# Adaptive-layernorm transformer block with causal attention and routed experts

A Trainium2 kernel in Tile, and a series of changes to it. Each change is traced through the code, then its result is given.

The kernel takes 8192 tokens in 16 chunks of 512 and runs attention for eight head pairs per chunk, one pair per step of the loop over `s`. A `table` deals the norm, residual and routing portions of the chunks out to those steps. Query, key, value and weighted-sum products go into PSUM banks that `mm_bank` hands out in turn over three tags, and the output projection adds into `po`; in `step_in_quarters` each product is made in two parts, one on each half of the 128 partition rows, kept apart by waits through a `nc.sync.nop()`. Normalised chunks are turned by a store to a DRAM tile `hd`, block loads into `hb` and a VectorE transpose, and after the loop the routed rows go through the experts. Tile derives the semaphores from the tiles that each instruction reads and writes, and a tile waits for its slot until the earlier tile in that slot is released.

## The inputs

The reference program's inputs, by name, type and shape:

~~~text
L0_attn_x: float32 [32, 256, 128]
L0_attn_W_qkv: float32 [3072, 128]
L0_attn_b_qkv: float32 [3072]
L0_attn_W_o: float32 [128, 1024]
L0_attn_b_o: float32 [128]
L0_ffn_gate_weight: float32 [32, 128]
L0_ffn_gate_bias: float32 [32]
L0_ffn_w_gate: float32 [32, 128, 64]
L0_ffn_w_up: float32 [32, 128, 64]
L0_ffn_w_down: float32 [32, 64, 128]
L0_ffn_shared_w_gate: float32 [128, 64]
L0_ffn_shared_w_up: float32 [128, 64]
L0_ffn_shared_w_down: float32 [64, 128]
L0_ffn_anchor_w_gate: float32 [16, 128, 32]
L0_ffn_anchor_w_up: float32 [16, 128, 32]
L0_ffn_anchor_w_down: float32 [16, 32, 128]
L0_c: float32 [32, 128]
L0_wmod: float32 [128, 768]
~~~

## The kernel

This version passes the check below. Parts that the changes do not touch are left out, as marked.

~~~python
from contextlib import ExitStack
import concourse.bass as bass
import concourse.tile as tile
from concourse import mybir
from concourse._compat import with_exitstack
from concourse.masks import make_identity
F32 = mybir.dt.float32
U32 = mybir.dt.uint32
AF = mybir.ActivationFunctionType
ALU = mybir.AluOpType
AX = mybir.AxisListType
PSUM = bass.MemoryType.PSUM
DRAM = bass.MemoryType.DRAM
P = 128
B, S, D = 32, 256, 128
H, DH = 16, 64
E, EI = 32, 64
NG = 4
EPG = E // NG
TOPK = 6
L, LI = 16, 32
SI = 64
CH = 512
NT = CH // P
BPC = CH // S
BLK = 32
NCH = B * S // CH
NP = H // 2
NE = E * EI // P
NA = L * LI // P
LN_EPS = 1e-5
RMS_EPS = 1.1920929e-07
BIG = 1e30
FILL = 2e30
MARK = 3e30
LISTS = 2 * B * S // CH + NG - 1
EARLY = 6
FIRST = 2 * (EARLY + 1) - (NG - 1)
LEVELS = (6, 8, 10, 12, 14, 15)
SPAN = B * S + CH
GW = EPG + L // NG + 1
OWN = 16
ROW = D + (NG - 1) * GW + OWN
NOWHERE = 4.0 * B * S
MAXT = B * S // CH
# ... lines 46 to 69 left out
):
# ... lines 71 to 74 left out
    const = ctx.enter_context(tc.tile_pool(name="const", bufs=1))
    wpool = ctx.enter_context(tc.tile_pool(name="weights", bufs=1))
    keep = ctx.enter_context(tc.tile_pool(name="keep", bufs=1))
    dram = ctx.enter_context(tc.tile_pool(name="scratch", bufs=1, space=DRAM))
    xin = ctx.enter_context(tc.tile_pool(name="xin", bufs=4))
    nin = ctx.enter_context(tc.tile_pool(name="nin", bufs=1))
    ln = ctx.enter_context(tc.tile_pool(name="ln", bufs=1))
    small = ctx.enter_context(tc.tile_pool(name="small", bufs=2))
    rt = ctx.enter_context(tc.tile_pool(name="route", bufs=1))
    rowp = ctx.enter_context(tc.tile_pool(name="rows", bufs=3))
    until_experts = ctx.enter_context(ExitStack())
    early = until_experts.enter_context(tc.tile_pool(name="early", bufs=1))
    def load(name, shape, src, eng, pool=early):
        t = pool.tile(shape, F32, tag=name, name=name)
        eng.dma_start(out=t, in_=src)
        return t
    ct_sb = load("ct_sb", [P, B], c_t, nc.sync)
    x0 = xin.tile([P, NT, D], F32, tag="xt", name="xt_0")
    nc.sync.dma_start(out=x0, in_=x_v[0])
    wmod_sb = early.tile([P, 6 * D], F32, tag="wmod_sb", name="wmod_sb")
    nc.sync.dma_start(out=wmod_sb[:, 0 : 2 * D], in_=wmod[:, 0 : 2 * D])
    bqk_sb = load("bqk_sb", [P, 2, NP], b_qk.rearrange("c p t -> p c t"), nc.scalar)
    wqkv_sb = early.tile([P, 3, H * DH], F32, tag="wqkv_sb", name="wqkv_sb")
    def load_qkv(c0, c1, f0, f1, eng):
        eng.dma_start(
            out=wqkv_sb[:, c0:c1, f0:f1],
            in_=w_qkv[c0:c1, :, f0:f1].rearrange("c m f -> m c f"),
        )
# ... lines 103 to 108 left out
    load_qkv(2, 3, CH, H * DH, nc.sync)
    wo_sb = load("wo_sb", [P, NP, D], w_o.rearrange("(t p) m -> p t m", p=P), nc.sync)
    gw_sb = load("gw_sb", [P, E], gate_w, nc.sync, wpool)
    x1_in = xin.tile([P, NT, D], F32, tag="xt", name="xt_1")
    nc.sync.dma_start(out=x1_in, in_=x_v[1])
    gb_sb = load("gb_sb", [P, E], gate_b.partition_broadcast(P), nc.sync, wpool)
    wd_sb = wpool.tile([P, NE, D], F32, tag="wd_sb", name="wd_sb")
    ad_sb = wpool.tile([P, NA, D], F32, tag="ad_sb", name="ad_sb")
    sg_sb = wpool.tile([P, SI], F32, tag="sg_sb", name="sg_sb")
    su_sb = wpool.tile([P, SI], F32, tag="su_sb", name="su_sb")
    sd_sb = wpool.tile([P, D], F32, tag="sd_sb", name="sd_sb")
    def late_loads():
        for g in range(NG):
            wd_g = w_down[g * EPG * EI : (g + 1) * EPG * EI].rearrange(
                "(e k i) m -> k i e m", e=EPG, i=P // EPG
            )
            for k in range(NE // NG):
                nc.sync.dma_start(out=wd_sb[:, g * (NE // NG) + k, :], in_=wd_g[k])
            nc.sync.dma_start(
                out=ad_sb[:, g, :],
                in_=an_down[g * P : (g + 1) * P].rearrange("(l i) m -> i l m", i=LI),
            )
        nc.sync.dma_start(out=sg_sb, in_=sh_gate)
        nc.sync.dma_start(out=su_sb, in_=sh_up)
        for h in range(P // SI):
            nc.sync.dma_start(out=sd_sb[h * SI : (h + 1) * SI], in_=sh_down)
    ident = const.tile([P, P], F32, tag="ident", name="ident")
    make_identity(nc, ident)
    mask = const.tile([P, 3, P], F32, tag="mask", name="mask")
    nc.gpsimd.memset(mask, 0.0)
    for blk, rows, base in ((0, slice(0, P), 0), (2, slice(0, DH), -DH), (2, slice(DH, P), 0)):
        nc.gpsimd.affine_select(
            out=mask[rows, blk, :],
            in_=mask[rows, blk, :],
            compare_op=ALU.is_ge,
            fill=BIG,
# ... lines 145 to 149 left out
    before = const.tile([P, NG, NG], F32, tag="before", name="before")
# ... lines 151 to 153 left out
    mhalf = const.tile([P, NT], F32, tag="mhalf", name="mhalf")
    nc.gpsimd.memset(mhalf, -0.5)
    behind = const.tile([P, P], F32, tag="behind", name="behind")
# ... lines 157 to 161 left out
    ones = const.tile([P, P], F32, tag="ones", name="ones")
    nc.gpsimd.memset(ones, 1.0)
    first = const.tile([P, 1], F32, tag="first", name="first")
    nc.gpsimd.memset(first, 0.0)
    nc.gpsimd.memset(first[0:1], 1.0)
    row_of = const.tile([P, NT], F32, tag="row_of", name="row_of")
# ... lines 168 to 171 left out
    tile_no = const.tile([P, LISTS, 1], F32, tag="tile_no", name="tile_no")
# ... lines 173 to 176 left out
    fulls = const.tile([P, 1, MAXT + 1], F32, tag="fulls", name="fulls")
# ... lines 178 to 181 left out
    origin = const.tile([P, NG], F32, tag="origin", name="origin")
# ... lines 183 to 186 left out
    rows_d = dram.tile([NG * SPAN + CH, ROW], F32, tag="rows_d", name="rows_d")
    blank = early.tile([P, NT, ROW], F32, tag="blank", name="blank")
# ... lines 189 to 191 left out
    BLANKS = (NG * SPAN + CH) // CH
    def write_blank(i):
        nc.sync.dma_start(
            out=rows_d[i * CH : (i + 1) * CH].rearrange("(p i) f -> p i f", i=NT), in_=blank
        )
    negbq = const.tile([P, NP], F32, tag="negbq", name="negbq")
    mod_dram = dram.tile([B, 6, D], F32, tag="mod_dram", name="mod_dram")
    gate_dram = dram.tile([B, D], F32, tag="gate_dram", name="gate_dram")
    nt_pool = until_experts.enter_context(tc.tile_pool(name="n_t", bufs=2))
    n_0 = nt_pool.tile([P, CH], F32, tag="n_t", name="n_t_0")
    ps_sc = ctx.enter_context(tc.tile_pool(name="ps_sc", bufs=1, space=PSUM))
    turns = [0]
    def score_bank(name, shape=(P, CH)):
        turns[0] += 1
        return ps_sc.tile(list(shape), F32, tag=f"sc{turns[0] % 4}", name=name)
# ... lines 207 to 210 left out
    with tc.tile_pool(name="mod", bufs=1) as mp, tc.tile_pool(
        name="mod_ps", bufs=1, space=PSUM
    ) as mps:
        TPB = NT // BPC
        silb = mp.tile([P, BPC, P], F32, tag="silb", name="silb")
        nc.scalar.activation(silb, ct_sb[:, 0:BPC].unsqueeze(2).to_broadcast([P, BPC, P]), AF.Silu)
        sil = mp.tile([P, B], F32, tag="sil", name="sil")
        nc.scalar.activation(sil, ct_sb, AF.Silu)
        ex0 = mp.tile([P, 1], F32, tag="ex0", name="ex0")
        nc.scalar.activation(ex0, first, AF.Exp)
        pmb = mps.tile([P, BPC, 2, D], F32, tag="pmb", name="pmb")
# ... lines 222 to 226 left out
        pm = mps.tile([B, 2, 4, D], F32, tag="pm", name="pm")
# ... lines 228 to 232 left out
        st0 = mp.tile([P, NT, 6], F32, tag="st0", name="st0")
        mv0 = mp.tile([P, NT, 2], F32, tag="mv0", name="mv0")
# ... lines 235 to 238 left out
        r0, nm0, ss0, rr0 = (
            mp.tile([P, NT], F32, tag=k, name=k) for k in ("r0", "nm0", "ss0", "rr0")
# ... lines 241 to 244 left out
        h0 = mp.tile([P, NT, D], F32, tag="h0", name="h0")
        pt0 = mps.tile([P, CH], F32, tag="pt0", name="pt0")
        for b in range(BPC):
# ... lines 248 to 258 left out
            for i in range(NT)[part]:
                sq0 = mp.tile([P, D], F32, tag="sq0", name=f"sq0_{i}")
# ... lines 261 to 263 left out
        mod = mp.tile([B, 7, D], F32, tag="mod", name="mod_sb")
        nc.vector.tensor_copy(mod[:, 0:3:2, :], pm[:, :, 0, :])
        nc.vector.tensor_scalar_add(mod[:, 1:4:2, :], pm[:, :, 1, :], 1.0)
        g, sgn = (mp.tile([B, 2, D], F32, tag=k, name=k) for k in ("g", "sgn"))
# ... lines 268 to 283 left out
    for c in range(NCH):
        x1_all.append(keep.tile([P, NT, D], F32, tag=f"x1_{c}", name=f"x1_{c}"))
        h2_all.append(keep.tile([P, CH], F32, tag=f"h2_{c}", name=f"h2_{c}"))
    NS = NCH * NP
    LAG = 2
    HALF = NP // 2
    kept = const.tile([P, len(LEVELS), NG], F32, tag="kept", name="kept")
    with ExitStack() as actx:
        qk = until_experts.enter_context(tc.tile_pool(name="qk", bufs=3))
        vp = until_experts.enter_context(tc.tile_pool(name="v", bufs=2))
        st = until_experts.enter_context(tc.tile_pool(name="st", bufs=LAG + 2))
        vsp = until_experts.enter_context(tc.tile_pool(name="vs", bufs=2))
        zp = until_experts.enter_context(tc.tile_pool(name="z", bufs=2))
        hdp = actx.enter_context(tc.tile_pool(name="hd", bufs=2, space=DRAM))
        sp = until_experts.enter_context(tc.tile_pool(name="s", bufs=4 * (LAG + 1)))
        ps_mm = actx.enter_context(tc.tile_pool(name="ps_mm", bufs=1, space=PSUM))
        ps_wo = actx.enter_context(tc.tile_pool(name="ps_wo", bufs=1, space=PSUM))
        turns_mm = [0]
        bank_of = {}
        def mm_bank(name):
            turns_mm[0] += 1
            bank_of[name] = f"mm{turns_mm[0] % 3}"
            return ps_mm.tile([P, CH], F32, tag=bank_of[name], name=name)
        chunk = [{} for _ in range(NCH)]
# ... lines 308 to 310 left out
        def by_batch(row):
            return row.unsqueeze(2).to_broadcast([P, BPC, TPB, D])
        def tokens(t):
            return t.rearrange("p (b i) d -> p b i d", b=BPC)
        def rsqrt(src, eps, name):
            e = small.tile([P, NT], F32, tag="rs_in", name=f"{name}_in")
            nc.gpsimd.tensor_scalar_add(e, src, eps)
            r = small.tile([P, NT], F32, tag="rs_out", name=f"{name}_out")
            nc.gpsimd.tensor_tensor(r, e, mhalf, ALU.pow)
            return r
        def moments(src, name):
            stats = small.tile([P, NT, 6], F32, tag="stats", name=f"{name}_stats")
            for i in range(NT):
                nc.vector.bn_stats(stats[:, i, :], src[:, i, :])
            return stats
        def aggregate(stats, name):
            mv = small.tile([P, NT, 2], F32, tag="mv", name=f"{name}_mv")
            for i in range(NT):
                nc.vector.bn_aggr(mv[:, i, :], stats[:, i, :])
            return mv
        def normalized(src, mv, name):
            r = rsqrt(mv[:, :, 1], LN_EPS, name)
            nm = small.tile([P, NT], F32, tag="nm", name=f"{name}_nm")
            nc.gpsimd.tensor_tensor(nm, mv[:, :, 0], r, ALU.mult)
            nc.gpsimd.tensor_scalar_mul(nm, nm, -1.0)
            xh = ln.tile([P, NT, D], F32, tag=f"xh{name[:3]}", name=f"{name}_xh")
            for i in range(NT):
                nc.gpsimd.tensor_scalar(
                    xh[:, i, :], src[:, i, :], r[:, i : i + 1], nm[:, i : i + 1],
                    ALU.mult, ALU.add,
                )
            return xh
        def modulated(dst, h, mb):
            for out_, op, j in ((h, ALU.mult, 1), (dst, ALU.add, 0)):
                for b in range(BPC):
                    part = slice(b * TPB, (b + 1) * TPB)
                    nc.gpsimd.tensor_tensor(
                        out_[:, part, :], h[:, part, :],
                        mb[:, b, j, :].unsqueeze(1).to_broadcast([P, TPB, D]), op,
                    )
        def load_blocks(dst, rows):
            return [
                nc.sync.dma_start(
                    out=dst[b * BLK : (b + 1) * BLK],
                    in_=rows[:, b * BLK : (b + 1) * BLK].rearrange("(x c) r -> c x r", c=BLK),
                )
                for b in range(P // BLK)
            ]
        def through_dram(src, tag, name):
            hd = hdp.tile([CH, D], F32, tag="hd", name=f"hd_{name}")
            nc.sync.dma_start(out=hd.rearrange("(i p) d -> p i d", p=P), in_=src)
            hb = ln.tile([P, CH // BLK, BLK], F32, tag=tag, name=f"hb_{name}")
            load_blocks(hb, hd)
            return hb.rearrange("p x r -> p (x r)")
        def batch_rows(c, first_row, tag):
            mb = nin.tile([P, BPC, 2, D], F32, tag=tag, name=f"{tag}_{c}")
            nc.sync.dma_start(
                out=mb,
                in_=mod_dram[c * BPC : (c + 1) * BPC, first_row : first_row + 2]
                .partition_broadcast(P),
            )
            return mb
        def load_x(c):
            xt = xin.tile([P, NT, D], F32, tag="xt", name=f"xt_{c}")
            nc.sync.dma_start(out=xt, in_=x_v[c])
            chunk[c].update(x=xt)
        def load_mod1(c):
            chunk[c]["mb"] = batch_rows(c, 0, "mb")
        def norm1_moments(c):
            chunk[c]["st1"] = moments(chunk[c]["x"], f"ln1_{c}")
        def norm1_aggregate(c):
            chunk[c]["mv1"] = aggregate(chunk[c].pop("st1"), f"ln1_{c}")
        def norm1_normalize(c):
            chunk[c]["h"] = normalized(chunk[c]["x"], chunk[c].pop("mv1"), f"ln1_{c}")
        def norm1_modulate(c):
            modulated(chunk[c]["h"], chunk[c]["h"], chunk[c].pop("mb"))
        def norm1_squares(c, half):
            if half == 0:
                chunk[c]["ss"] = small.tile([P, NT], F32, tag="ss", name=f"ss_{c}")
            for i in range(half * NT // 2, (half + 1) * NT // 2):
                sq = ln.tile([P, D], F32, tag="sq", name=f"sq_{c}_{i}")
                nc.scalar.activation(
                    sq, chunk[c]["h"][:, i, :], AF.Square, accum_out=chunk[c]["ss"][:, i : i + 1]
                )
        def norm1_scale(c):
            h = chunk[c]["h"]
            ms = small.tile([P, NT], F32, tag="ms", name=f"ms_{c}")
            nc.gpsimd.tensor_scalar_mul(ms, chunk[c].pop("ss"), 1.0 / D)
            r = rsqrt(ms, RMS_EPS, f"rms_{c}")
            for i in range(NT):
                nc.gpsimd.tensor_scalar_mul(h[:, i, :], h[:, i, :], r[:, i : i + 1])
        def norm1_turn(c):
            n_t = nt_pool.tile([P, CH], F32, tag="n_t", name=f"n_t_{c}")
            nc.vector.transpose(n_t, chunk[c].pop("hb"))
            chunk[c]["n"] = n_t
        def norm1_send(c):
            chunk[c]["hb"] = through_dram(chunk[c].pop("h"), "xhln1", f"ln1_{c}")
        def in_halves(ps, a, b, start=True, stop=True, exchanged=False):
            for h in range(2):
                r = slice(h * DH, (h + 1) * DH)
                to = slice((1 - h) * DH, (2 - h) * DH) if exchanged else r
                nc.tensor.matmul(ps[to], a[:, r], b, start=start, stop=stop)
        def values(h2, i):
            c, j = divmod(h2, 2)
            if i == 0:
                step_of["v", h2] = vp.tile([P, NT, CH], F32, tag="vt", name=f"v_{c}_{j}")
            pv = mm_bank(f"pv_{c}_{j}_{i}")
            in_halves(
                pv, chunk[c]["n"][:, i * P : (i + 1) * P], wqkv_sb[:, 2, j * CH : (j + 1) * CH],
                exchanged=i % 2 == 1,
            )
            return lambda: nc.vector.tensor_add(
                step_of["v", h2][:, i, :], pv, bv_sb[:, j * CH : (j + 1) * CH]
            )
        def query_product(s):
            c, t = divmod(s, NP)
            pq = mm_bank(f"pq_{s}")
            in_halves(pq, wqkv_sb[:, 0, t * P : (t + 1) * P], chunk[c]["n"])
            q = qk.tile([P, CH], F32, tag="q", name=f"q_{s}")
            step_of["q", s] = q
            return lambda: nc.vector.tensor_scalar(
                q, pq, -1.0, negbq[:, t : t + 1], ALU.mult, ALU.add
            )
        def key_product(s):
            c, t = divmod(s, NP)
            pk = mm_bank(f"pk_{s}")
            in_halves(pk, wqkv_sb[:, 1, t * P : (t + 1) * P], chunk[c]["n"])
            k = qk.tile([P, CH], F32, tag="k", name=f"k_{s}")
            step_of["k", s] = k
            return lambda: nc.scalar.activation(
                k, pk, AF.Identity, bias=bqk_sb[:, 1, t : t + 1]
            )
        def score_products(s):
            q, k = step_of.pop(("q", s)), step_of.pop(("k", s))
            ps = []
            for b in range(BPC):
                o = b * S
                pb = score_banks[b]
                for n in range(S // DH):
                    half = (0, 1, 1, 0)[n]
                    for h in range(2):
                        r = slice(h * DH, (h + 1) * DH)
                        nc.tensor.matmul(
                            pb[h][
                                half * DH : (half + 1) * DH,
# ... lines 456 to 466 left out
            step_of["mn", s] = st.tile([P, BPC, 2, 2], F32, tag="mn", name=f"mn_{s}")
            step_of["sm", s] = st.tile([P, BPC, 2, 2], F32, tag="sm", name=f"sm_{s}")
        def lowest(s, b, h):
            ps, mn = step_of["ps", s][b][h], step_of["mn", s]
            e = sp.tile([P, 3 * P], F32, tag="e", name=f"e_{s}_{b}_{h}")
# ... lines 472 to 478 left out
        def exponential(s, b, h):
            e, mn, sm = step_of["e", s][b][h], step_of["mn", s], step_of["sm", s]
            for kb in range(2):
                cols = slice(0, 2 * P) if kb == 0 else slice(2 * P, 3 * P)
                nc.scalar.activation(
                    e[:, cols], e[:, cols], AF.Exp, bias=mn[:, b, kb, h : h + 1], scale=-1.0,
                    accum_out=sm[:, b, kb, h : h + 1],
                )
        def inverse_sums(s):
            sm = step_of.pop(("sm", s))
            rc = st.tile([P, BPC, 2, 2], F32, tag="rc", name=f"rc_{s}")
            nc.vector.reciprocal(
                rc.rearrange("p b k h -> p (b k h)"), sm.rearrange("p b k h -> p (b k h)")
            )
            step_of["rc", s] = rc
        def scaled_values(s):
            c, t = divmod(s, NP)
            vt, rc = step_of["v", s // HALF], step_of.pop(("rc", s))
            vs = vsp.tile([P, BPC * 2, 2, DH], F32, tag="vs", name=f"vs_{s}")
# ... lines 498 to 508 left out
        def weighted_sums(s):
            vs, es = step_of.pop(("vs", s)), step_of.pop(("e", s))
            pav = mm_bank(f"pav_{s}")
            for b in range(BPC):
                o = b * S
                for kb in range(2):
                    for h in range(2):
                        e = es[b][h]
                        nc.tensor.matmul(
                            pav[h * DH : (h + 1) * DH, o + kb * P : o + S],
                            vs[:, 2 * b + kb, h, :],
                            e[:, 0 : 2 * P] if kb == 0 else e[:, 2 * P : 3 * P],
                            start=kb == 0,
                            stop=kb == 1,
                        )
            step_of["pav", s] = pav
        def heads_out(s):
            z = zp.tile([P, CH], F32, tag="z", name=f"z_{s}")
            nc.scalar.copy(z, step_of.pop(("pav", s)))
            step_of["z", s] = z
        def project(s):
            c, t = divmod(s, NP)
            if t == 0:
                chunk[c]["po"] = ps_wo.tile([P, NT, D], F32, tag="po", name=f"po_{c}")
            z = step_of.pop(("z", s))
            for i in range(NT):
                in_halves(
                    chunk[c]["po"][:, i, :], z[:, i * P : (i + 1) * P], wo_sb[:, t, :],
                    start=t == 0 and i == 0, stop=t == NP - 1 and i == NT - 1,
                )
        def part_of(n):
            return slice(n * DH, (n + 1) * DH)
        def wait_for(made, first):
            tc.add_manual_dep(
                made.ins, first.ins.name,
                mybir.DependencyInfo(mybir.DependencyClass.Sync, mybir.DependencyReason.DATA),
                reason="both halves of the rows add to one bank",
            )
        def done(made):
            seen = nc.sync.nop()
            wait_for(seen, made)
            return seen
        def quarters(ps, r, a, b, start, stop, exchanged=False, behind=None):
            for h in range(2):
                made = nc.tensor.matmul(
                    ps[part_of(1 - h if exchanged else h)], a[part_of(r), part_of(h)],
                    b[part_of(r)], start=start, stop=stop,
                )
                if h == 0 and behind is not None:
                    wait_for(made, behind)
            return made
        def sums_of_quarter(s, pav, b, n, start, stop, behind=None):
            r = (0, 1, 1, 0)[n]
            at = n // 2 * P + n * DH
            for h in range(2):
                made = nc.tensor.matmul(
                    pav[part_of(h), b * S + n * DH : (b + 1) * S],
                    step_of["vs", s][part_of(r), 2 * b + n // 2, h, :],
                    step_of["e", s][b][h][part_of(r), at : n // 2 * P + S],
                    start=start, stop=stop,
                )
                if h == 0 and behind is not None:
                    wait_for(made, behind)
            return made
        def step_in_quarters(s):
            w, o = s - LAG, s - LAG - 1
            c, t = divmod(s + 2, NP)
            co, to = divmod(o, NP)
            h2, i = s // HALF + 1, s % HALF
            cv, j = divmod(h2, 2)
            n = chunk[c]["n"]
            nv = chunk[cv]["n"][:, i * P : (i + 1) * P]
            if i == 0:
                step_of["v", h2] = vp.tile([P, NT, CH], F32, tag="vt", name=f"v_{cv}_{j}")
            z = step_of.pop(("z", o))
            qw, kw = (wqkv_sb[:, k, t * P : (t + 1) * P] for k in range(2))
            vw = wqkv_sb[:, 2, j * CH : (j + 1) * CH]
            def output_part(r, k, behind=None):
                return quarters(
                    chunk[co]["po"][:, k, :], r, z[:, k * P : (k + 1) * P], wo_sb[:, to, :],
                    start=to == 0 and r == 1 and k == 0,
                    stop=to == NP - 1 and r == 0 and k == NT - 1, behind=behind,
                )
            if to == 0:
                chunk[co]["po"] = ps_wo.tile([P, NT, D], F32, tag="po", name=f"po_{co}")
            pav = mm_bank(f"pav_{s}")
            sums_of_quarter(w, pav, 0, 0, True, False)
            rest_of_values()
            sums_of_quarter(w, pav, 0, 3, False, False)
            sums_of_quarter(w, pav, 1, 0, False, False)
            output_part(1, 0, behind=later.pop("po", None))
            sums = done(sums_of_quarter(w, pav, 1, 3, False, False))
            pq = mm_bank(f"pq_{s}")
            queries = quarters(pq, 0, qw, n, True, False)
            for x in range(1, NT):
                made = output_part(1, x)
            step_of["pav", w] = pav
            sums_of_quarter(w, pav, 0, 1, False, False, behind=sums)
            pk = mm_bank(f"pk_{s}")
            before_ = done(queries), done(made)
            keys = done(quarters(pk, 0, kw, n, True, False))
            sums_of_quarter(w, pav, 0, 2, False, False)
            sums_of_quarter(w, pav, 1, 1, False, False)
            sums_of_quarter(w, pav, 1, 2, False, True)
            step_of.pop(("vs", w)), step_of.pop(("e", w))
            heads_out(w)
            quarters(pq, 1, qw, n, False, True, behind=before_[0])
            for x in range(NT):
                made = output_part(0, x, behind=None if x else before_[1])
            later["po"] = done(made)
            q, k = (qk.tile([P, CH], F32, tag=x, name=f"{x}_{s + 2}") for x in "qk")
            step_of["q", s + 2], step_of["k", s + 2] = q, k
            later["q"] = lambda: nc.vector.tensor_scalar(
                q, pq, -1.0, negbq[:, t : t + 1], ALU.mult, ALU.add
            )
            quarters(pk, 1, kw, n, False, True, behind=keys)
            later["k"] = lambda: nc.scalar.activation(
                k, pk, AF.Identity, bias=bqk_sb[:, 1, t : t + 1]
            )
            pv = mm_bank(f"pv_{s}")
            values_ = done(quarters(pv, 0, nv, vw, True, False, exchanged=i % 2 == 1))
            def rest():
                quarters(pv, 1, nv, vw, False, True, exchanged=i % 2 == 1, behind=values_)
                later["v"] = lambda: nc.vector.tensor_add(
                    step_of["v", h2][:, i, :], pv, bv_sb[:, j * CH : (j + 1) * CH]
                )
            later["pv"] = rest
        later = {}
        def rest_of_values():
            later.pop("pv", lambda: None)()
        def evict(name):
            later.pop(name, lambda: None)()
        def load_mods(c):
            chunk[c]["mg"] = batch_rows(c, 4, "mg")
            chunk[c]["mb2"] = batch_rows(c, 2, "mb2")
        def rest_bias(c):
            x = tokens(chunk[c]["x"])
            for b in range(BPC):
                nc.gpsimd.tensor_tensor(
                    x[:, b], x[:, b], by_batch(chunk[c]["mg"][:, :, 1, :])[:, b], ALU.add
                )
        def rest_gate(c):
            o_t = ln.tile([P, NT, D], F32, tag="o_t", name=f"o_t_{c}")
# ... lines 652 to 658 left out
        def rest_sum(c):
            nc.vector.tensor_add(x1_all[c], chunk[c].pop("x"), chunk[c].pop("o_t"))
        def norm2_moments(c):
            chunk[c]["st2"] = moments(x1_all[c], f"ln2_{c}")
        def norm2_aggregate(c):
            chunk[c]["mv2"] = aggregate(chunk[c].pop("st2"), f"ln2_{c}")
        def norm2_normalize(c):
            chunk[c]["xh"] = normalized(x1_all[c], chunk[c].pop("mv2"), f"ln2_{c}")
        def norm2_modulate(c):
            rows = rowp.tile([P, NT, ROW], F32, tag="rows", name=f"rows_{c}")
            nc.gpsimd.memset(rows[:, :, D + NG * GW :], 0.0)
            modulated(rows[:, :, 0:D], chunk[c].pop("xh"), chunk[c].pop("mb2"))
            chunk[c]["rows"] = rows
        def norm2_turn(c):
            nc.vector.transpose(h2_all[c], chunk[c].pop("hb2"))
        def norm2_send(c):
            chunk[c]["hb2"] = through_dram(chunk[c]["rows"][:, :, 0:D], "xhln2", f"ln2_{c}")
        def t_(shape, tag, c, dt=F32):
            return rt.tile([P, *shape], dt, tag=tag, name=f"{tag}_{c}")
        def spare(name):
            if "spare" in step_of:
                return step_of["spare"]
            return score_bank(name, (P, P))
        def route_logits(c):
            h2 = h2_all[c]
            pl = spare(f"pl_{c}").rearrange("p (i e) -> p i e", e=E)
            for i in range(NT):
                in_halves(pl[:, i, :], h2[:, i * P : (i + 1) * P], gw_sb)
            th = t_([NT, E], "th", c)
            nc.scalar.activation(th, pl, AF.Tanh, scale=0.5)
            chunk[c]["th"] = th
        def spares(columns):
            return [score_banks[1][r][:, 3 * P : 3 * P + columns] for r in range(2)]
# ... lines 692 to 701 left out
        def both(out_, ps):
            nc.vector.tensor_copy(out_, ps[0])
            nc.vector.tensor_add(out_, out_, ps[1])
        def logits_tanh(c):
            x, th = t_([NT, E], "lg", c), t_([NT, E], "th", c)
            both(x.rearrange("p i e -> p (i e)"), chunk[c].pop("pl"))
            nc.scalar.activation(th, x, AF.Tanh, scale=0.5)
            chunk[c]["th"] = th
        def route_sigmoid(c):
            sig = t_([NT, E], "sig", c)
            nc.vector.tensor_scalar(sig, chunk[c].pop("th"), 0.5, 0.5, ALU.mult, ALU.add)
            chunk[c]["sig"] = sig
# ... lines 714 to 766 left out
        def new_counts(c):
            counts[c] = rt.tile([P, NT + 1, NG], F32, tag="cnt", name=f"cnt_{c}", bufs=2)
            return counts[c]
        def route_counts(c):
            cnt, gm = counts[c], chunk[c]["gm"]
            for i in range(NT):
                nc.gpsimd.tensor_tensor(cnt[:, i + 1, :], cnt[:, i, :], gm[:, i, :], ALU.add)
# ... lines 774 to 796 left out
        def ranks_sum(c):
            counts.pop(c)
            at = t_([NT + 1, NG], "at", c)
            both(at.rearrange("p i g -> p (i g)"), chunk[c].pop("pr"))
            ranks_kept(c, at)
# ... lines 802 to 809 left out
        def route_place(c):
# ... lines 811 to 818 left out
            ix = rt.tile([P, 2, NT], U32, tag="ix", name=f"ix_{c}", bufs=2)
# ... lines 820 to 876 left out
        def route_send(c, n):
            rows, ix = chunk[c]["rows"], chunk[c]["ix"]
            i, k = divmod(n, 2)
            sent = nc.gpsimd.indirect_dma_start(
                out=rows_d[:, :],
                out_offset=bass.IndirectOffsetOnAxis(ap=ix[:, k, i : i + 1], axis=0),
                in_=rows[:, i, :],
                in_offset=None,
                bounds_check=NG * SPAN - 1,
                oob_is_err=False,
            )
            tc.declare_no_dep(sent.ins, group="rows", reason="each row is written once")
            tc.add_to_no_dep_group("rows", sent.ins)
            if c > EARLY:
                tc.declare_no_dep(
                    sent.ins, group="first tiles", reason="they hold rows of earlier chunks"
                )
                tc.add_to_no_dep_group("late rows", sent.ins)
        TOP, PROD, MID, END, LAST = range(5)
        NORM1 = 11
        table = [
            (-15, END, load_x),
            (-15, END, load_mod1),
            (-14, MID, norm1_moments),
            (-13, MID, norm1_aggregate),
            (-12, END, norm1_normalize),
            (-11, END, norm1_modulate),
            (-10, END, lambda c: norm1_squares(c, 0)),
            (-9, END, lambda c: norm1_squares(c, 1)),
            (-8, END, norm1_scale),
            (-7, END, norm1_send),
            (-4, TOP, norm1_turn),
            (7, END, load_mods),
            (9, END, rest_bias),
            (11, TOP, rest_gate),
            (12, MID, rest_sum),
            (13, MID, norm2_moments),
            (14, PROD, norm2_aggregate),
            (14, END, norm2_normalize),
            (15, END, norm2_modulate),
            (16, END, norm2_send),
            (19, PROD, norm2_turn),
            (19, PROD, route_logits),
# ... lines 920 to 922 left out
            (22, MID, lambda c: route_merge(c, 1)),
            (22, END, route_groups),
            (23, PROD, route_mask),
            (23, END, route_counts),
            (23, MID, route_top),
            (24, PROD, lambda c: route_marks(c, 6)),
# ... lines 929 to 931 left out
            (26, PROD, route_place),
            (26, END, route_write),
            *(
                (at, END, lambda c, n=n: route_send(c, n))
                for n, at in enumerate((27, 27, 27, 27, 28, 29, 29, 30))
            ),
        ]
        def k_(shape, tag, dt=F32):
            return const.tile([P, *shape], dt, tag=tag, name=tag)
        def i_(tag, pattern, base=0):
            t = k_([n for _, n in pattern], tag)
            nc.gpsimd.iota(
                t, pattern=pattern, base=base, channel_multiplier=0,
                allow_small_or_imprecise_dtypes=True,
            )
            return t
        full, taken = k_([1, NG], "full"), k_([1, NG], "taken")
        opened = k_([len(LEVELS), NG], "opened")
        def wide(tag, name, n, k):
            t = rt.tile([P, (LISTS - FIRST) * len(LEVELS) * NG], F32, tag=f"seg_{tag}", name=name)
            return t[:, 0 : n * k].rearrange("p (n k) -> p n k", k=k)
# ... lines 953 to 962 left out
        def sums_before(n_tiles, name):
            K = n_tiles.shape[1]
            ends = [rt.tile([P, 1, 32], F32, tag=f"ends{i}", name=f"{name}_{i}") for i in range(2)]
# ... lines 966 to 976 left out
        class Tiles:
            def __init__(self, n, segments, name):
                self.n, self.K, self.name = n, segments, name
                self.count, self.row = k_([segments], f"{name}_n"), k_([segments], f"{name}_r")
                self.where = k_([2, n], f"{name}_where")
                self.table = k_([2, n], f"{name}_table", U32)
            def steps(self):
                n, K, name = self.n, self.K, self.name
                box = {}
                def a():
                    box["begin"], box["end"] = sums_before(self.count, name)
                def b():
                    begin, end = box["begin"], box["end"]
                    no = tile_no[:, 0:n, :].to_broadcast([P, n, K])
                    box["in"] = wide("in", f"{name}_in", n, K)
                    box["ge"] = wide("ge", f"{name}_ge", n, K)
                    nc.vector.tensor_tensor(box["in"], no, begin.to_broadcast([P, n, K]), ALU.is_ge)
                    nc.vector.tensor_tensor(box["ge"], no, end.to_broadcast([P, n, K]), ALU.is_ge)
                def c():
                    nc.vector.tensor_sub(box["in"], box["in"], box["ge"])
                    nc.vector.scalar_tensor_tensor(
                        box["begin"][:, 0, :], box["begin"][:, 0, :], -float(CH), self.row,
                        ALU.mult, ALU.add,
                    )
                def d():
                    nc.vector.tensor_tensor(
                        box["ge"], box["in"], box["begin"].to_broadcast([P, n, K]), ALU.mult
                    )
                    nc.vector.tensor_reduce(self.where[:, 1, :], box["ge"], AX.X, ALU.add)
# ... lines 1006 to 1014 left out
                def f():
# ... lines 1016 to 1018 left out
                    past = rt.tile([P, n], F32, tag="seg_past", name=f"{name}_past")
# ... lines 1020 to 1022 left out
                    blank_ = rt.tile([P, n], F32, tag="seg_blank", name=f"{name}_blank")
# ... lines 1024 to 1028 left out
                def g():
                    nc.vector.tensor_copy(self.table, self.where)
# ... lines 1031 to 1033 left out
        def open_first():
            count_tiles(full, kept[:, 0:1, :], True)
            nc.vector.tensor_copy(first_tiles.count, full[:, 0, :])
            nc.vector.tensor_copy(first_tiles.row, origin)
        def count_taken():
            begin, _ = sums_before(full[:, 0, :], "tk")
            nc.vector.tensor_scalar(
                taken, begin, -1.0, float(FIRST), ALU.mult, ALU.add
            )
            nc.vector.tensor_scalar_max(taken, taken, 0.0)
            nc.vector.tensor_tensor(taken, taken, full, ALU.min)
# ... lines 1045 to 1056 left out
        QUARTERS = range(LAG + 1, NS - HALF)
# ... lines 1058 to 1061 left out
        def portions_of(c):
            for at, where, portion in table[0 if c else NORM1 :]:
                if portion in in_quarters and c * NP + at in QUARTERS:
                    yield from in_quarters[portion]
                else:
                    yield at, where, portion
        portions = {}
        soon = {-6: 0, -5: 0, -4: 0, -3: 0, -2: 1, -1: 1, 0: 2, 1: 2}
        for c in range(NCH):
            for at, where, portion in portions_of(c):
                if c == 1 and portion is load_x:
                    continue
                if c == 1:
                    at = soon.get(at + NP, at + NP) - NP
                portions.setdefault(c * NP + at, []).append((where, portion, c))
        def deal(s, where):
            for w, portion, c in portions.get(s, []):
                if w == where:
                    portion(c)
        for n, portion in enumerate([open_first, count_taken, *first_tiles.steps()]):
            portions.setdefault((EARLY + 4) * NP + n, []).append((END, lambda c, p=portion: p(), 0))
        nc.gpsimd.memset(new_counts(0), 0.0)
        nc.gpsimd.tensor_scalar_mul(counts[0][:, 0, :], origin, first)
# ... lines 1085 to 1094 left out
        for s in range(NS + LAG + 1):
            if s == NP + 1:
                late_loads()
# ... lines 1098 to 1151 left out
        rwp = actx.enter_context(tc.tile_pool(name="rw", bufs=4, reuse_waits="tile"))
        wp = actx.enter_context(tc.tile_pool(name="gw", bufs=3, reuse_waits="tile"))
        mp = actx.enter_context(tc.tile_pool(name="meta", bufs=3, reuse_waits="tile"))
        bcp = actx.enter_context(tc.tile_pool(name="bc", bufs=3, reuse_waits="tile"))
        yp = actx.enter_context(tc.tile_pool(name="y", bufs=3, reuse_waits="tile"))
        share = actx.enter_context(tc.tile_pool(name="share", bufs=6, reuse_waits="tile"))
        fin = actx.enter_context(tc.tile_pool(name="fin", bufs=4, reuse_waits="tile"))
        hid = actx.enter_context(tc.tile_pool(name="hid", bufs=3, reuse_waits="tile"))
        cwd = actx.enter_context(tc.tile_pool(name="cwd", bufs=3, space=DRAM))
        y_d = dram.tile([2 * B * S, D], F32, tag="y_d", name="y_d")
        KU = EPG * EI // P
        PAIRS = NCH // 2 - 1
        S_ = [{} for _ in range(NCH)]
        T = [{} for _ in range(LISTS)]
        for j in range(LISTS):
            T[j]["of"] = (first_tiles, j) if j < FIRST else (other_tiles, j - FIRST)
        def fetch_rows(j):
# ... lines 1169 to 1172 left out
            t["rw"] = rwp.tile([P, NT, OWN], F32, tag="rw", name=f"rw_{j}")
            t["rh"] = rwp.tile([P, CH // BLK, BLK], F32, tag="rh", name=f"rh_{j}")
# ... lines 1175 to 1190 left out
        def fetch_weights(j):
            t = T[j]
            g = t.pop("g_sp")
            for key, src, srca in (("wg", w_gate, an_gate), ("wu", w_up, an_up)):
                raw = wp.tile([P, KU * P + P], F32, tag=f"{key}r", name=f"{key}r_{j}")
# ... lines 1196 to 1200 left out
        def split_weights(j, key):
            t = T[j]
            raw = t[key]
            w = wp.tile([P, KU + 1, P], F32, tag=key, name=f"{key}_{j}", bufs=2)
# ... lines 1205 to 1213 left out
        def weights_turn(j):
            t = T[j]
            rw = t.pop("rw")
            t["ix"] = mp.tile([P, NT], U32, tag="ix", name=f"iy_{j}", bufs=5)
            nc.vector.tensor_copy(t["ix"], rw[:, :, GW - 1])
            pc = ps_mm.tile([NT * OWN, P], F32, tag="mm1", name=f"pc_{j}")
            nc.tensor.transpose(pc, rw.rearrange("p i w -> p (i w)"), ident)
            cwt = mp.tile([NT * OWN, P], F32, tag="cwt", name=f"cwt_{j}", bufs=2)
            nc.scalar.copy(cwt, pc)
            cd = cwd.tile([OWN, CH], F32, tag="cd", name=f"cd_{j}")
            nc.sync.dma_start(out=cd.rearrange("w (i p) -> i w p", p=P), in_=cwt)
            t["cd"] = cd
        def weights_spread(j):
            t = T[j]
            cd = t.pop("cd")
            bt = bcp.tile([P, 2, CH], F32, tag="bt", name=f"bt_{j}")
# ... lines 1230 to 1235 left out
        def rows_turn(j):
            t = T[j]
            t["h"] = mp.tile([P, CH], F32, tag="h", name=f"h_{j}", bufs=2)
            nc.vector.transpose(t["h"], t.pop("rh").rearrange("p x r -> p (x r)"))
        def up(j, k, part):
# ... lines 1241 to 1249 left out
            a = hid.tile([P, CH], F32, tag="a", name=f"a_{j}_{k}_{part.start}")
# ... lines 1251 to 1254 left out
        def down(j, k, part, a):
# ... lines 1256 to 1261 left out
            if k == 0:
                t["py"] = (
                    ps_mm.tile([P, NT, D], F32, tag="mm0", name=f"py_{j}_{part.start}")
                    if (j + (part.start == NT // 2)) % 2
                    else ps_wo.tile([P, NT, D], F32, tag="po", name=f"py_{j}_{part.start}")
# ... lines 1267 to 1277 left out
        def send(j, part):
            t = T[j]
            y = yp.tile([P, NT, D], F32, tag="y", name=f"y_{j}_{part.start}")
# ... lines 1281 to 1294 left out
        def shared_up(n):
# ... lines 1296 to 1302 left out
            a = hid.tile([P, CH], F32, tag="a", name=f"sa_{n}")
# ... lines 1304 to 1306 left out
        def shared_down(n, a, banks):
            cs = 2 * n, 2 * n + 1
            py = [
                p.tile([P, NT, D], F32, tag=tag, name=f"sy_{c}")
# ... lines 1311 to 1334 left out
        def pass_load(c, queue=nc.sync):
            t = S_[c]
            t["s"] = [
                share.tile([P, NT, D], F32, tag="s", name=f"s{k}_{c}") for k in range(2)
# ... lines 1339 to 1347 left out
        def load_gate(c):
            S_[c]["gate"] = fin.tile([P, BPC, D], F32, tag="gate", name=f"gate_{c}")
            nc.sync.dma_start(
                out=S_[c]["gate"],
                in_=gate_dram[c * BPC : (c + 1) * BPC].partition_broadcast(P),
            )
# ... lines 1354 to 1362 left out
        def pass_rest(c, b):
            s0, s1 = (tokens(s)[:, b] for s in S_[c]["s"])
            part = slice(b * TPB, (b + 1) * TPB)
            nc.vector.tensor_add(s0, s0, s1)
            nc.vector.tensor_tensor(s0, s0, by_batch(S_[c]["gate"])[:, b], ALU.mult)
            nc.vector.tensor_add(s0, s0, x1_all[c][:, part])
            nc.sync.dma_start(out=out_v[c][:, part], in_=s0)
        def pass_out(c):
            s0 = S_[c]["s"][0]
            nc.vector.tensor_add(s0, s0, x1_all[c])
            nc.sync.dma_start(out=out_v[c], in_=s0)
# ... lines 1374 to 1459 left out
def kernel(**inputs):
# ... lines 1461 to 1465 left out
    def get(name):
        return _np.asarray(inputs["L0_" + name])
# ... lines 1468 to 1491 left out
    for name, a in host.items():
        a = _np.ascontiguousarray(a)
        arrays[f"in_{name}_dram"] = a
        args.append(
            nc.dram_tensor(
# ... lines 1497 to 1499 left out
    args.append(nc.dram_tensor("out_0_dram", (B * S, D), F32, kind="ExternalOutput").ap())
# ... lines 1501 to 1505 left out
~~~

## The check

Each version is built for the chip and then run in the instruction-level simulator with its race detector on. The run must end, and the outputs must be finite and agree with the reference within bounds. A version can fail by a data race (a PSUM bank conflict among them), a semaphore race, a deadlock, NaN or inf, wrong values, a read of memory that it has not written, or a refusal by the build. The simulator fills memory that was never written with NaN and refuses most reads of bytes that still belong to an earlier tile. Tile gives a tile its slot at its first write; tiles of one tag take their slots in the order in which the code first writes them, while other ready work may be reordered; a deadlock over slots is found when the kernel is built.

## Change 1, to the kernel above

~~~diff
--- before.py
+++ after.py
@@ -123,15 +123,15 @@
                 "(e k i) m -> k i e m", e=EPG, i=P // EPG
             )
             for k in range(NE // NG):
-                nc.sync.dma_start(out=wd_sb[:, g * (NE // NG) + k, :], in_=wd_g[k])
-            nc.sync.dma_start(
+                yield nc.sync.dma_start(out=wd_sb[:, g * (NE // NG) + k, :], in_=wd_g[k])
+            yield nc.sync.dma_start(
                 out=ad_sb[:, g, :],
                 in_=an_down[g * P : (g + 1) * P].rearrange("(l i) m -> i l m", i=LI),
             )
-        nc.sync.dma_start(out=sg_sb, in_=sh_gate)
-        nc.sync.dma_start(out=su_sb, in_=sh_up)
+        yield nc.sync.dma_start(out=sg_sb, in_=sh_gate)
+        yield nc.sync.dma_start(out=su_sb, in_=sh_up)
         for h in range(P // SI):
-            nc.sync.dma_start(out=sd_sb[h * SI : (h + 1) * SI], in_=sh_down)
+            yield nc.sync.dma_start(out=sd_sb[h * SI : (h + 1) * SI], in_=sh_down)
     ident = const.tile([P, P], F32, tag="ident", name="ident")
     make_identity(nc, ident)
     mask = const.tile([P, 3, P], F32, tag="mask", name="mask")
@@ -356,9 +356,11 @@
                 )
                 for b in range(P // BLK)
             ]
-        def through_dram(src, tag, name):
+        def to_dram(src, name):
             hd = hdp.tile([CH, D], F32, tag="hd", name=f"hd_{name}")
             nc.sync.dma_start(out=hd.rearrange("(i p) d -> p i d", p=P), in_=src)
+            return hd
+        def from_dram(hd, tag, name):
             hb = ln.tile([P, CH // BLK, BLK], F32, tag=tag, name=f"hb_{name}")
             load_blocks(hb, hd)
             return hb.rearrange("p x r -> p (x r)")
@@ -404,7 +406,9 @@
             nc.vector.transpose(n_t, chunk[c].pop("hb"))
             chunk[c]["n"] = n_t
         def norm1_send(c):
-            chunk[c]["hb"] = through_dram(chunk[c].pop("h"), "xhln1", f"ln1_{c}")
+            chunk[c]["hd"] = to_dram(chunk[c].pop("h"), f"ln1_{c}")
+        def norm1_back(c):
+            chunk[c]["hb"] = from_dram(chunk[c].pop("hd"), "xhln1", f"ln1_{c}")
         def in_halves(ps, a, b, start=True, stop=True, exchanged=False):
             for h in range(2):
                 r = slice(h * DH, (h + 1) * DH)
@@ -672,7 +676,9 @@
         def norm2_turn(c):
             nc.vector.transpose(h2_all[c], chunk[c].pop("hb2"))
         def norm2_send(c):
-            chunk[c]["hb2"] = through_dram(chunk[c]["rows"][:, :, 0:D], "xhln2", f"ln2_{c}")
+            chunk[c]["hd2"] = to_dram(chunk[c]["rows"][:, :, 0:D], f"ln2_{c}")
+        def norm2_back(c):
+            chunk[c]["hb2"] = from_dram(chunk[c].pop("hd2"), "xhln2", f"ln2_{c}")
         def t_(shape, tag, c, dt=F32):
             return rt.tile([P, *shape], dt, tag=tag, name=f"{tag}_{c}")
         def spare(name):
@@ -893,7 +899,7 @@
                 )
                 tc.add_to_no_dep_group("late rows", sent.ins)
         TOP, PROD, MID, END, LAST = range(5)
-        NORM1 = 11
+        NORM1 = 12
         table = [
             (-15, END, load_x),
             (-15, END, load_mod1),
@@ -905,6 +911,7 @@
             (-9, END, lambda c: norm1_squares(c, 1)),
             (-8, END, norm1_scale),
             (-7, END, norm1_send),
+            (-6, END, norm1_back),
             (-4, TOP, norm1_turn),
             (7, END, load_mods),
             (9, END, rest_bias),
@@ -915,6 +922,7 @@
             (14, END, norm2_normalize),
             (15, END, norm2_modulate),
             (16, END, norm2_send),
+            (17, END, norm2_back),
             (19, PROD, norm2_turn),
             (19, PROD, route_logits),
             (20, MID, route_sigmoid),
@@ -1092,9 +1100,10 @@
         query_product(1)()
         key_product(1)()
         blanks = list(range(BLANKS))
+        late = late_loads()
         for s in range(NS + LAG + 1):
-            if s == NP + 1:
-                late_loads()
+            if s > 2 * NP:
+                next(late, None)
             ahead = s + 2 < NS
             deal(s, TOP)
             evict("k")
~~~

It turns `late_loads` into a generator advanced one DMA per step once `s > 2 * NP`, and splits `through_dram` into `to_dram` and `from_dram`, dealt as separate portions. Two things are to be checked: whether all transfers into `wd_sb`, `ad_sb`, `sg_sb`, `su_sb` and `sd_sb` are issued before their readers, and whether each `hd` is stored before its block loads and each `hb` slot passes between tiles in order under the new table.

`late_loads` yields 24 transfers: five per group over four groups, then `sg_sb`, `su_sb` and two halves of `sd_sb`. Each `next(late, None)` issues its DMA before suspending, so steps 17 to 40 issue all 24, and the loop runs to step 130. The expert functions `down`, `shared_up` and `shared_down` are defined below that loop, so all 24 precede them.

`norm1_send(c)` and `norm1_back(c)` fall on steps 8c − 7 and 8c − 6, `norm2_send(c)` and `norm2_back(c)` on 8c + 16 and 8c + 17. From step 16 to step 113 the two uses alternate. For chunk 1, `soon` puts send and back on step 2, send listed first. The Trainium skill ("DMA: Bandwidth & Descriptors") says a queue does not order a read behind an earlier write; `hd` is a tile, so Tile adds that wait.

`hb` shares the one-slot tag `xhln1` with `xh`: stored at 8c − 7, refilled at 8c − 6, read by `norm1_turn` at 8c − 4 TOP, passed on at 8c − 4 END. On `xhln2`, `norm2_modulate` last reads `xh` at 8c + 15, the block loads refill the slot at 8c + 17, `norm2_turn` reads it at 8c + 19, and the next `xh` takes it at 8c + 22. `NORM1 = 12` skips chunk 0's twelve rows.

Verdict: it passes the check.

Result: the version passed the check.

## Change 2, to the kernel above

~~~diff
--- before.py
+++ after.py
@@ -621,7 +621,7 @@
             later["q"] = lambda: nc.vector.tensor_scalar(
                 q, pq, -1.0, negbq[:, t : t + 1], ALU.mult, ALU.add
             )
-            quarters(pk, 1, kw, n, False, True, behind=keys)
+            quarters(pk, 0, kw, n, False, True, behind=keys)
             later["k"] = lambda: nc.scalar.activation(
                 k, pk, AF.Identity, bias=bqk_sb[:, 1, t : t + 1]
             )
~~~

It changes the row-half argument of the second `quarters` call on `pk` in `step_in_quarters` from 1 to 0. Two things are to be checked: whether the two calls on `pk` together contract every row of `kw` and `n` exactly once, and whether `behind=keys` orders the second call's matmuls after the first's in that bank.

In `quarters` each matmul contracts `a[part_of(r), part_of(h)]` with `b[part_of(r)]`, 64 of the 128 rows. The opening call, `keys = done(quarters(pk, 0, kw, n, True, False))`, takes rows 0 to 63. The closing call now passes 0 as well, so it takes rows 0 to 63 again. `pk` ends as twice the product over the first 64 features; rows 64 to 127 of `kw` and `n` never enter it.

`quarters` returns its `h == 1` matmul, `done` ties a `nc.sync.nop()` to it, and the closing call's `h == 0` matmul waits for that nop through `wait_for`. Matmuls complete in program order, so both opening matmuls have finished before the closing ones add. That place holds: every write is ordered, and the start and stop flags form one proper group.

The fault is therefore purely one of values. `later["k"]` adds the bias to this `pk` and writes the `k` of step `s + 2`, while `q` still comes from halves 0 and 1. `score_products` uses that pair, so the softmax weights, `pav`, `z` and `po` follow wrong scores, and the output is wrong.

Verdict: it gives wrong values.

Result: the version gave wrong values.

~~~text
output 0 (32, 256, 128): relative error 3.426e-01 (under 2e-2 is asked for); farthest at (15, 250, 50): -0.378598690032959 for -4.4957275390625
~~~

## Change 3, to the kernel above

~~~diff
--- before.py
+++ after.py
@@ -626,9 +626,9 @@
                 k, pk, AF.Identity, bias=bqk_sb[:, 1, t : t + 1]
             )
             pv = mm_bank(f"pv_{s}")
-            values_ = done(quarters(pv, 0, nv, vw, True, False, exchanged=i % 2 == 1))
+            values_ = done(quarters(pv, 1, nv, vw, True, False, exchanged=i % 2 == 1))
             def rest():
-                quarters(pv, 1, nv, vw, False, True, exchanged=i % 2 == 1, behind=values_)
+                quarters(pv, 0, nv, vw, False, True, exchanged=i % 2 == 1, behind=values_)
                 later["v"] = lambda: nc.vector.tensor_add(
                     step_of["v", h2][:, i, :], pv, bv_sb[:, j * CH : (j + 1) * CH]
                 )
~~~

It exchanges the row halves of the two `quarters` calls on `pv`, so half 1 opens the sum and half 0, in `rest`, closes it. Two things are to be checked: whether the two calls cover each row half once, with the `start=True` call first in every quadrant written, and whether `behind=values_` still separates the two halves' writes to the bank across the step boundary.

Each `quarters` call contracts the 64 rows `part_of(r)` of `nv` and `vw`. The opening call now has `r` = 1, rows 64 to 127, and the one in `rest` has `r` = 0, rows 0 to 63, so every row enters once. Both pass the same `exchanged`, so token halves meet on the same partitions. The opening call issues two matmuls with `start=True`, one per 64 partitions. The Trainium skill ("PSUM — Partial Sum Buffer") says such a matmul clears the bits over its bank and the quadrants it writes; together they cover all four, and `rest` then adds where the bits are set.

`values_` is a `nc.sync.nop()` behind the opening call's `h == 1` matmul, and matmuls complete in program order, so both are finished when it passes. The `h == 0` matmul in `rest` waits for it. The closure keeps `pv` until `rest_of_values()`; in the next call of `step_in_quarters` the only matmuls written before it are those of `sums_of_quarter(w, pav, 0, 0, True, False)`, and that `pav` is one turn of `mm_bank` later, in another bank. The turn that returns to the tag of `pv` is that step's `pk`, allocated after `rest_of_values()`. The halves stay apart and add up to the same sum.

Verdict: it passes the check.

Result: the version passed the check.

## Change 4, to the kernel above

~~~diff
--- before.py
+++ after.py
@@ -304,6 +304,8 @@
             turns_mm[0] += 1
             bank_of[name] = f"mm{turns_mm[0] % 3}"
             return ps_mm.tile([P, CH], F32, tag=bank_of[name], name=name)
+        def continued(name):
+            return ps_mm.tile([P, CH], F32, tag=bank_of[name], name=f"{name}_on")
         chunk = [{} for _ in range(NCH)]
         chunk[0].update(x=x0, n=n_0)
         chunk[1].update(x=x1_in)
@@ -554,22 +556,16 @@
                     ps[part_of(1 - h if exchanged else h)], a[part_of(r), part_of(h)],
                     b[part_of(r)], start=start, stop=stop,
                 )
-                if h == 0 and behind is not None:
-                    wait_for(made, behind)
-            return made
-        def sums_of_quarter(s, pav, b, n, start, stop, behind=None):
+        def sums_of_quarter(s, pav, b, n, start, stop):
             r = (0, 1, 1, 0)[n]
             at = n // 2 * P + n * DH
             for h in range(2):
-                made = nc.tensor.matmul(
+                nc.tensor.matmul(
                     pav[part_of(h), b * S + n * DH : (b + 1) * S],
                     step_of["vs", s][part_of(r), 2 * b + n // 2, h, :],
                     step_of["e", s][b][h][part_of(r), at : n // 2 * P + S],
                     start=start, stop=stop,
                 )
-                if h == 0 and behind is not None:
-                    wait_for(made, behind)
-            return made
         def step_in_quarters(s):
             w, o = s - LAG, s - LAG - 1
             c, t = divmod(s + 2, NP)
@@ -583,52 +579,56 @@
             z = step_of.pop(("z", o))
             qw, kw = (wqkv_sb[:, k, t * P : (t + 1) * P] for k in range(2))
             vw = wqkv_sb[:, 2, j * CH : (j + 1) * CH]
-            def output_part(r, k, behind=None):
-                return quarters(
+            def output_part(r, k):
+                quarters(
                     chunk[co]["po"][:, k, :], r, z[:, k * P : (k + 1) * P], wo_sb[:, to, :],
-                    start=to == 0 and r == 1 and k == 0,
-                    stop=to == NP - 1 and r == 0 and k == NT - 1, behind=behind,
-                )
-            if to == 0:
-                chunk[co]["po"] = ps_wo.tile([P, NT, D], F32, tag="po", name=f"po_{co}")
+                    start=to == 0 and r == 0 and k == 0,
+                    stop=r == 1 and k == NT - 1,
+                )
+            def output_bank(name):
+                chunk[co]["po"] = ps_wo.tile([P, NT, D], F32, tag="po", name=f"po_{co}_{to}{name}")
             pav = mm_bank(f"pav_{s}")
-            sums_of_quarter(w, pav, 0, 0, True, False)
+            sums_of_quarter(w, pav, 0, 1, True, False)
             rest_of_values()
+            sums_of_quarter(w, pav, 0, 2, False, False)
+            sums_of_quarter(w, pav, 1, 1, False, False)
+            output_bank("")
+            output_part(0, 0)
+            sums_of_quarter(w, pav, 1, 2, False, True)
+            pq = mm_bank(f"pq_{s}")
+            quarters(pq, 1, qw, n, True, True)
+            for x in range(1, NT):
+                output_part(0, x)
+            pav = continued(f"pav_{s}")
+            step_of["pav", w] = pav
+            sums_of_quarter(w, pav, 0, 0, False, False)
+            pk = mm_bank(f"pk_{s}")
+            quarters(pk, 1, kw, n, True, True)
             sums_of_quarter(w, pav, 0, 3, False, False)
             sums_of_quarter(w, pav, 1, 0, False, False)
-            output_part(1, 0, behind=later.pop("po", None))
-            sums = done(sums_of_quarter(w, pav, 1, 3, False, False))
-            pq = mm_bank(f"pq_{s}")
-            queries = quarters(pq, 0, qw, n, True, False)
-            for x in range(1, NT):
-                made = output_part(1, x)
-            step_of["pav", w] = pav
-            sums_of_quarter(w, pav, 0, 1, False, False, behind=sums)
-            pk = mm_bank(f"pk_{s}")
-            before_ = done(queries), done(made)
-            keys = done(quarters(pk, 0, kw, n, True, False))
-            sums_of_quarter(w, pav, 0, 2, False, False)
-            sums_of_quarter(w, pav, 1, 1, False, False)
-            sums_of_quarter(w, pav, 1, 2, False, True)
+            sums_of_quarter(w, pav, 1, 3, False, True)
             step_of.pop(("vs", w)), step_of.pop(("e", w))
             heads_out(w)
-            quarters(pq, 1, qw, n, False, True, behind=before_[0])
+            pq = continued(f"pq_{s}")
+            quarters(pq, 0, qw, n, False, True)
+            output_bank("_on")
             for x in range(NT):
-                made = output_part(0, x, behind=None if x else before_[1])
-            later["po"] = done(made)
+                output_part(1, x)
             q, k = (qk.tile([P, CH], F32, tag=x, name=f"{x}_{s + 2}") for x in "qk")
             step_of["q", s + 2], step_of["k", s + 2] = q, k
             later["q"] = lambda: nc.vector.tensor_scalar(
                 q, pq, -1.0, negbq[:, t : t + 1], ALU.mult, ALU.add
             )
-            quarters(pk, 1, kw, n, False, True, behind=keys)
+            pk = continued(f"pk_{s}")
+            quarters(pk, 0, kw, n, False, True)
             later["k"] = lambda: nc.scalar.activation(
                 k, pk, AF.Identity, bias=bqk_sb[:, 1, t : t + 1]
             )
             pv = mm_bank(f"pv_{s}")
-            values_ = done(quarters(pv, 0, nv, vw, True, False, exchanged=i % 2 == 1))
+            quarters(pv, 1, nv, vw, True, True, exchanged=i % 2 == 1)
             def rest():
-                quarters(pv, 1, nv, vw, False, True, exchanged=i % 2 == 1, behind=values_)
+                pv = continued(f"pv_{s}")
+                quarters(pv, 0, nv, vw, False, True, exchanged=i % 2 == 1)
                 later["v"] = lambda: nc.vector.tensor_add(
                     step_of["v", h2][:, i, :], pv, bv_sb[:, j * CH : (j + 1) * CH]
                 )
~~~

It removes the waits between row halves in `step_in_quarters`, reorders the halves, and continues each sum in a new tile of the same tag. Two things are to be checked: whether `start=False` matmuls into each continued tile add to the partial sums its predecessor left, and whether each hand-over makes one row half's matmuls wait until the other's have completed in that bank.

The first part of the sum is `sums_of_quarter(w, pav, 0, 1, True, False)`, which writes columns 64 to 255 of `pav`, followed by quarter 2 on columns 128 to 255. Then `pav = continued(f"pav_{s}")` calls `ps_mm.tile` again: same tag, but a new tile that has written nothing. Its first use is `sums_of_quarter(w, pav, 0, 0, False, False)` on columns 0 to 255. The Trainium skill ("PSUM — Partial Sum Buffer") says a matmul without the first flag adds where the bit is set, so this matmul must read columns 64 to 255, whose bytes belong to the earlier `pav`. The simulator refuses that read.

For the hand-over, the tag has `bufs=1`, so the new tile takes the slot only on a release that depends on all accessors of the old one. That gives an order, but the release ends the old tile and passes no data on.

`pq`, `pk`, `pv` and `po` are continued in the same way. `QUARTERS` begins at `LAG + 1`, where `to` is 0 and `output_bank("")` opens with `start=True`, so `pav` is met first. For this read only the simulator's rule is broken: on a chip the bank still holds the sums.

Verdict: it reads memory that it has not written, or goes out of bounds.

Result: the version read memory that it had not written, or went out of bounds.

~~~text
RuntimeError: Attempt to read data for psum tensor pav_3_on_680 (id: 29) accessed memory that's potentially conflicting with
  - pav_3_659 (line 306, id: 26)
~~~

## Change 5, to the kernel above

~~~diff
--- before.py
+++ after.py
@@ -424,7 +424,7 @@
             )
         def query_product(s):
             c, t = divmod(s, NP)
-            pq = mm_bank(f"pq_{s}")
+            pq = ps_mm.tile([P, CH], F32, tag="mm0", name=f"pq_{s}")
             in_halves(pq, wqkv_sb[:, 0, t * P : (t + 1) * P], chunk[c]["n"])
             q = qk.tile([P, CH], F32, tag="q", name=f"q_{s}")
             step_of["q", s] = q
@@ -433,7 +433,7 @@
             )
         def key_product(s):
             c, t = divmod(s, NP)
-            pk = mm_bank(f"pk_{s}")
+            pk = ps_mm.tile([P, CH], F32, tag="mm0", name=f"pk_{s}")
             in_halves(pk, wqkv_sb[:, 1, t * P : (t + 1) * P], chunk[c]["n"])
             k = qk.tile([P, CH], F32, tag="k", name=f"k_{s}")
             step_of["k", s] = k
@@ -508,7 +508,7 @@
             step_of["vs", s] = vs
         def weighted_sums(s):
             vs, es = step_of.pop(("vs", s)), step_of.pop(("e", s))
-            pav = mm_bank(f"pav_{s}")
+            pav = ps_mm.tile([P, CH], F32, tag="mm0", name=f"pav_{s}")
             for b in range(BPC):
                 o = b * S
                 for kb in range(2):
~~~

It allocates `pq`, `pk` and `pav` in `query_product`, `key_product` and `weighted_sums` under the fixed tag `mm0` instead of through `mm_bank`. Two things are to be checked: whether each `mm0` tile's last reader can run without depending on a later `mm0` tile, and whether tiles that `mm_bank` places on `mm0`, such as `pv`, are finished with before the slot passes on.

The last reader of `pq` is `nc.vector.tensor_scalar` into `q`, of `pk` the activation into `k`, of `pav` the copy in `heads_out` into `z`. None of them names a second `ps_mm` tile, so the only slot that each can wait for is that of its own output. `q` and `k` have three slots each: step `s` waits for `score_products(s - 3)`, which writes `score_banks`. `z` has two: step `s` waits for `project(s - 2)`, which writes `po`. The `e` tiles, four per step in twelve slots, wait for `weighted_sums` three steps back. Every slot wait points to a lower step, so no reader depends on a later `mm0` tile. A reader traced after the next tile's matmuls can still run ahead of them, and the one bank merely serialises.

`pv` from `values` is read by `nc.vector.tensor_add` into the `vt` tile. The first quartered step, `s` = 3, has `h2` = 1 and `i` = 3, so that half was opened by `values`; halves 0 and 1 take the two `vt` slots and wait for nobody. `step_in_quarters` still takes all four tiles from `mm_bank`, in rotation over the three tags. The release of a `pv` on `mm0` depends on its add, so the slot passes on afterwards; the matmuls in `rest` are written before the tile that waits for this one, and the add needs no new `ps_mm` slot, so it can run ahead of that tile.

Verdict: it passes the check.

Result: the version passed the check.
